# A change to a kernel

A Trainium2 kernel in raw Bass. Each change is traced through the code before it is run; then its result is given, and at the end why.

## The inputs

From the reference program:

~~~python
kernel_name = 'mk_gnn_resnorm_d1_gnn_r8_0db782'
_drawn_inputs = setup_inputs
def setup_inputs(seed: int=0):
    np.random.seed(seed)
    _w = jnp.asarray
    def _rec_inputs():
        import jax
        import jax.numpy as jnp
        _gk = jax.random.key(seed)
        x = -0.0001006 + 1 * jax.random.normal(jax.random.fold_in(_gk, 1), (6250, 96), jnp.float32)
        src = jax.random.randint(jax.random.fold_in(_gk, 2), (100000,), 0, 6250, jnp.int32)
        dst = jax.random.randint(jax.random.fold_in(_gk, 3), (100000,), 0, 6250, jnp.int32)
        _o = jnp.argsort(dst, stable=True)
        src = src[_o]
        dst = dst[_o]
        edge_attr_96 = 5.93493e-05 + 1.00006 * jax.random.normal(jax.random.fold_in(_gk, 11), (100000, 96), jnp.float32)
        return (x, src, dst, edge_attr_96)
    x, src, dst, edge_attr_96 = _rec_inputs()
    def _L0_gnn_setup():
        import jax, jax.numpy as jnp
        import numpy as np
        N_NODES = 6250
        N_EDGES = 100000
        IN_DIM = 96
        NUM_HEADS = 8
        HEAD_DIM = IN_DIM // NUM_HEADS
        key = jax.random.key(seed)
        ks = jax.random.split(key, 11)
        s = 1.0 / np.sqrt(IN_DIM)
        return {'x': jax.random.normal(ks[0], (N_NODES, IN_DIM), dtype=jnp.float32), 'edge_index': jax.random.randint(ks[1], (2, N_EDGES), 0, N_NODES, dtype=jnp.int64), 'edge_attr': jax.random.normal(ks[2], (N_EDGES, IN_DIM), dtype=jnp.float32), 'Wq': jax.random.normal(ks[3], (IN_DIM, IN_DIM), dtype=jnp.float32) * s, 'bq': jax.random.normal(ks[4], (IN_DIM,), dtype=jnp.float32) * s, 'Wk': jax.random.normal(ks[5], (IN_DIM, IN_DIM), dtype=jnp.float32) * s, 'bk': jax.random.normal(ks[6], (IN_DIM,), dtype=jnp.float32) * s, 'We': jax.random.normal(ks[7], (IN_DIM, IN_DIM), dtype=jnp.float32) * s, 'be': jax.random.normal(ks[8], (IN_DIM,), dtype=jnp.float32) * s, 'Wv': jax.random.normal(ks[9], (IN_DIM, IN_DIM), dtype=jnp.float32) * s, 'bv': jax.random.normal(ks[10], (IN_DIM,), dtype=jnp.float32) * s}
    _L0_gnn_all = _L0_gnn_setup()
    _L0_gnn_in = {k: v for k, v in _L0_gnn_all.items() if k in ('Wq', 'bq', 'Wk', 'bk', 'We', 'be', 'Wv', 'bv')}
    del _L0_gnn_all
    return {'x': x, 'src': src, 'dst': dst, 'edge_attr_96': edge_attr_96, 'L0_gnn_Wq': _L0_gnn_in['Wq'], 'L0_gnn_bq': _L0_gnn_in['bq'], 'L0_gnn_Wk': _L0_gnn_in['Wk'], 'L0_gnn_bk': _L0_gnn_in['bk'], 'L0_gnn_We': _L0_gnn_in['We'], 'L0_gnn_be': _L0_gnn_in['be'], 'L0_gnn_Wv': _L0_gnn_in['Wv'], 'L0_gnn_bv': _L0_gnn_in['bv']}
def setup_inputs(seed=0):
    import zlib
    import numpy as np
    out = dict(_drawn_inputs(seed))
    spreads = {}
    factors = {}
    for name, (base, spread) in spreads.items():
        noise = np.random.default_rng([zlib.crc32(name.encode()), seed]).standard_normal(out[name].shape)
        drawn = base * np.exp(spread * noise) if base else spread * noise
        out[name] = jnp.asarray(drawn.astype(out[name].dtype))
    for name, factor in factors.items():
        out[name] = (out[name] * factor).astype(out[name].dtype)
    return out
~~~

## The kernel

This version passes the check below. Parts that the changes do not touch are left out, as marked.

~~~python
import concourse.bass as bass
from concourse import mybir
from contextlib import ExitStack
P = 128
N = 6250
E = 100000
D = 96
H = 8
HD = D // H
DA = D + 1
T = 8
GE = T * P
NB = 96
TAIL_TILES = (8, 4, 2)
NG = NB + len(TAIL_TILES)
NW = -(-N // P)
NR = (NW + 1) * P
ML = D + H
EPS_Z = 1e-6
EPS_LN = 1e-5
U = 8
CLOSE = 2 * U
TABLE_PACE = {2: 6, 3: 14}
TURNS = NB // U
XG = 4
KV_CHUNKS = (4, 6, 10, 10, 8, 6, 4, 2)
Q_CHUNKS = (10, 10, 10, 10, 5, 5)
OT = NW
QB = 5
QW = 42
QR = 3 * QW
PW = 104
LEFT = 20
BG = 4
NBLK = NB // BG + 1
BC = 3
BW = BC * P
BT = 2 * BG
QRING = 4
EAR = 4
RELR = 2 * BG
NX = NR + 4 * P
BLOCK_STEPS = 11
BLOCK_PLACES = {(0, 1): 0, (0, 2): 1, (0, 3): 2, (0, 4): 3, (0, 5): 4, (1, 0): 5, (1, 1): 6, (2, 0): 7, (2, 1): 8, (2, 2): 9,
                (2, 3): 10, (2, 4): 11}
def chunked(sizes):
    return [(sum(sizes[:c]), size) for c, size in enumerate(sizes)]
def lap(r, k, ring):
    return (U // ring) * r + k // ring + 1
def gnn_program(nc, xT, xrows, src, dst_group, dst_tile, eaT, w_node, w_edge, out):
    f32, bf16, i32 = mybir.dt.float32, mybir.dt.bfloat16, mybir.dt.int32
    ALU, ACT, AX = mybir.AluOpType, mybir.ActivationFunctionType, mybir.AxisListType
    kv_table = nc.dram_tensor("kv_table", (NR, 2 * D), f32, kind="Internal").ap()
    q_table = nc.dram_tensor("q_table", (NR, 3 * D), bf16, kind="Internal").ap()
    rel_table = nc.dram_tensor("rel_table", (NG, GE), bf16, kind="Internal").ap()
    range_table = nc.dram_tensor("range_table", (2, NG, 2), f32, kind="Internal").ap()
    acc_table = nc.dram_tensor("acc_table", (NR, ML), f32, kind="Internal").ap()
    ctx = ExitStack()
    with ctx:
        def sb(name, shape, dt):
            return ctx.enter_context(nc.sbuf_tensor(name, shape, dt))
        def ps(name, shape, dt):
            return ctx.enter_context(nc.psum_tensor(name, shape, dt))
        sems = []
        def sem(name):
            sems.append(ctx.enter_context(nc.semaphore(name)))
            return sems[-1]
# ... lines 68 to 100 left out
        node_id = sb("node_id", [P, 1], f32)
        node_row = sb("node_row", [P, P], f32)
        idx = sb("idx", [P, NG * T], i32)
        ea = sb("ea", [DA, EAR, GE], f32)
        qwin = sb("qwin", [P, QRING, 2, D], bf16)
        place = sb("place", [P, 2, T, PW], f32)
        q_rest = place[:].rearrange("p s t c -> p (s t c)")[:, 0:2 * QB * D].rearrange("p (b j d) -> p b j d", b=2, j=QB)
        qke = sb("qke", [P, T, D], f32)
        logit = sb("logit", [P, T * H], f32)
        clipped = sb("clipped", [P, 2, T * H], f32)
        msg = sb("msg", [P, 2, T, ML], f32)
        accT = sb("accT", [ML, 2, BW], f32)
        accs = sb("accs", [QW, ML], f32)
        xb = sb("xb", [P, 2, BC, D], f32)
        xlast = sb("xlast", [P, 1, D], f32)
        yb = sb("yb", [P, BC, D], f32)
        ob = sb("ob", [P, 2, BC, D], f32)
        rzb = sb("rzb", [P, 2, BC, H], f32)
        bn = sb("bn", [P, BC, 6], f32)
        stat = sb("stat", [P, BC, 2], f32)
        spread = sb("spread", [P, 6, BC], f32)
        psE = ps("psE", [P, 2, 512], f32)
        psQ = ps("psQ", [P, 2, 512], f32)
        psA = ps("psA", [P, 512], f32)
        psT = ps("psT", [P, 2, 512], f32)
        psI = ps("psI", [P, 512], f32)
        ps_ids = psI[:, 0:P]
        kv_banks = [psE[:, 0], psE[:, 1], psA[:], psT[:, 0]]
        turn_banks, conv_banks = [psE[:, 1], psT[:, 0], psQ[:, 0], psQ[:, 1]], [psA[:], psT[:, 1]]
        q_banks = [psQ[:, 0], psQ[:, 1], psT[:, 1], psE[:, 0]]
        w_in, we_in, dst_in, ones_set = sem("w_in"), sem("we_in"), sem("dst_in"), sem("ones_set")
        xt_in = [sem(f"xt_in{c}") for c in range(len(KV_CHUNKS))]
        ids_made, ids_up, zero_set = sem("ids_made"), sem("ids_up"), sem("zero_set")
        kv_mm, kv_up, kv_out = sem("kv_mm"), sem("kv_up"), sem("kv_out")
        q_mm, q_hi, q_r, q_mid, q_up = sem("q_mm"), sem("q_hi"), sem("q_r"), sem("q_mid"), sem("q_up")
        q_out = sem("q_out")
        range_up, range_out, range_in = sem("range_up"), sem("range_out"), sem("range_in")
        tables_chain, tables_up, rel_out = sem("tables_chain"), sem("tables_up"), sem("rel_out")
        idx_in, idx_rest_in = sem("idx_in"), sem("idx_rest_in")
        xg_in = [sem(f"xg_in{i}") for i in range(XG)]
        turned, turned_up, conv_mm, conv_up = sem("turned"), sem("turned_up"), sem("conv_mm"), sem("conv_up")
        kv_in = [sem(f"kv_in{i}") for i in range(U)]
        ea_in = [sem(f"ea_in{i}") for i in range(EAR)]
        rel_in = [sem(f"rel_in{i}") for i in range(RELR)]
        qwin_in = [sem(f"qwin_in{i}") for i in range(QRING)]
        block_up, block_turned = sem("block_up"), sem("block_turned")
        xb_in = [sem(f"xb_in{i}") for i in range(2)]
        xlast_in, ob_out = sem("xlast_in"), sem("ob_out")
        block_steps, block_root = sem("block_steps"), sem("block_root")
        stats_seen = sem("stats_seen")
        window_up, acc_out = sem("window_up"), sem("acc_out")
        e_done, q_done, sum_done = sem("e_done"), sem("q_done"), sem("sum_done")
        pick_done, place_done = sem("pick_done"), sem("place_done")
        e_up, qe_done, t_done = sem("e_up"), sem("qe_done"), sem("t_done")
        qke_done, logit_done = sem("qke_done"), sem("logit_done")
        clip_done, msg_done = sem("clip_done"), sem("msg_done")
        wt_done = sem("wt_done")
        last_root = sem("last_root")
        log_done, fin_done = sem("log_done"), sem("fin_done")
        loads_begun, stores_begun = sem("loads_begun"), sem("stores_begun")
        def column(at):
            return max(0, sum(tiles(n) for n in range(at - at % BG, at)) * T - LEFT)
        def tiles(at):
            return TAIL_TILES[at - NB] if at >= NB else T
        def engine_turns(eng, body, unrolled):
            if unrolled:
                for at in range(NG + 1):
                    body(at // U, at % U, at)
                return
            for at in range(2 * U):
                body(at // U, at % U, at)
            with eng.Fori(2, TURNS - 1) as r:
                for k in range(U):
                    body(r, k, 2 * U + k)
            for at in range(NB - U, NG + 1):
                body(at // U, at % U, at)
        def edge_pass(first):
            def load_rel(sp, g, slot):
                sp.dma_start(rel[0:QR, slot],
                             rel_table[bass.ds(g, 1), :].broadcast_to([QR, GE])).then_inc(rel_in[slot], 16)
            def load_ea(sp, g, slot):
                sp.dma_start(ea[0:D, slot].unsqueeze(1),
                             eaT[bass.ds(g, 1)].rearrange("g d e -> d g e")).then_inc(ea_in[slot], 16)
            def window_rows(sp, g, count):
                return nc.values_load_multi_w_load_instructions(
                    qbase_int[0:1, bass.ds(2 * g, 2 * count)], engines=[sp.engine], min_val=0, max_val=NR - QW)[1]
            def load_windows(sp, slot, bases):
                for h in range(2):
                    sp.dma_start(qwin[0:QR, slot, h],
                                 q_table[bass.ds(bases[h], QW), :].rearrange("p (s d) -> (p s) d", s=3)
                                 ).then_inc(qwin_in[slot], 16)
            with nc.Block() as block:
                @block.sync
                def _(sp):
                    if first:
                        sp.dma_start(idx[:, 0:XG * T], src[:, 0:XG * T]).then_inc(idx_in, 16)
                        sp.dma_start(wn[:], w_node).then_inc(w_in, 16)
                        for c, (tile, size) in enumerate(chunked(KV_CHUNKS)):
                            cols = slice(tile * P, (tile + size) * P)
                            sp.dma_start(xt[0:D, cols], xT[:, cols]).then_inc(xt_in[c], 16)
                            if c == 1:
                                sp.dma_start(dstg[:], dst_group).then_inc(dst_in, 16)
                                sp.dma_start(dstp[:], dst_tile).then_inc(dst_in, 16)
                                sp.dma_start(idx[:, XG * T:], src[:, XG * T:]).then_inc(idx_rest_in, 16)
                        sp.dma_start(we[:], w_edge).then_inc(we_in, 16)
                        for c, (tile, size) in enumerate(chunked(KV_CHUNKS)):
# ... lines 207 to 213 left out
                            if c == 2:
                                sp.wait_ge(range_out, 16)
                                sp.dma_start(ranges_all[:].rearrange("p m c -> p (m c)"),
                                             range_table.rearrange("m g h -> (m g h)").unsqueeze(0)
                                             .broadcast_to([P, 4 * NG])).then_inc(range_in, 16)
                    sp.wait_ge(tables_up, 1)
                    sp.dma_start(rel_table, rel_group[:]).then_inc(rel_out, 16)
                    if first:
                        for c, (tile, size) in enumerate(chunked(Q_CHUNKS)):
                            if c == 0:
                                for g in range(EAR):
                                    load_ea(sp, g, g)
                            sp.wait_ge(q_up, (tile + size) // QB)
                            sp.dma_start(q_table[tile * P:(tile + size) * P, :].rearrange("(p t) f -> p t f", p=P),
                                         q_parts[:, tile:tile + size].rearrange("p t s d -> p t (s d)")
# ... lines 229 to 242 left out
                    def load_rows(q, half):
                        base = sp.value_load(block_int[0:1, bass.ds(q, 1)], min_val=0, max_val=NR - P)
                        sp.dma_start(xb[:, half].rearrange("p t d -> p (t d)"),
                                     xrows[bass.ds(base, BW), :].rearrange("(p t) d -> p (t d)", p=P)
                                     ).then_inc(xb_in[half], 16)
                    def store_rows(q, half, at):
                        base = sp.value_load(block_int[0:1, bass.ds(q, 1)], min_val=0, max_val=NR - P)
                        if at >= 3 * BG:
                            sp.wait_ge(ob_out, 16 * q)
                            sp.sem_inc(stores_begun, 1)
                        sp.wait_ge(fin_done, BC * q + BC)
                        sp.dma_start(out[bass.ds(base, BW), :].rearrange("(p t) d -> p (t d)", p=P),
                                     ob[:, half].rearrange("p t d -> p (t d)")).then_inc(ob_out, 16)
                    ahead = []
                    def loads(r, k, at):
# ... lines 258 to 261 left out
                        sp.sem_inc(loads_begun, 1)
                        if j == 0 and at + QRING < NG:
                            ahead[:] = window_rows(sp, g + QRING, min(BG, NG - at - QRING))
                        if at + QRING < NG:
# ... lines 266 to 269 left out
                            load_rel(sp, g + RELR, k % RELR)
                        if not first:
                            return
                        if j == 0 and at < NB:
                            if at >= 2 * BG:
                                sp.wait_ge(block_steps, BLOCK_STEPS * q - 2 * BLOCK_STEPS + 4)
                                sp.sem_inc(stores_begun, 1)
                            load_rows(q, half)
                        if j == 1 and at >= 2 * BG:
                            store_rows(q - 2, half, at)
                    engine_turns(sp, loads, first)
                    if first:
                        base = sp.value_load(block_int[0:1, bass.ds(NBLK - 1, 1)], min_val=0, max_val=NR - P)
                        sp.dma_start(xlast[:, 0], xrows[bass.ds(base, P), :]).then_inc(xlast_in, 16)
                        store_rows(NBLK - 2, (NBLK - 2) % 2, NG)
                        sp.wait_ge(ob_out, 16 * (NBLK - 1))
                        sp.wait_ge(fin_done, BC * (NBLK - 1) + 1)
                        sp.dma_start(out[bass.ds(base, P), :], ob[:, 0, 0]).then_inc(ob_out, 16)
                        sp.wait_ge(ob_out, 16 * NBLK)
                    else:
                        base = sp.value_load(block_int[0:1, bass.ds(0, 1)], min_val=0, max_val=NR - P)
                        sp.wait_ge(window_up, 1)
                        sp.dma_start(acc_table[bass.ds(base, QW), :], accs[:]).then_inc(acc_out, 16)
                        sp.wait_ge(acc_out, 16)
                @block.gpsimd
                def _(pool):
                    if first:
                        nc.gpsimd.iota(node_id[:], pattern=[[0, 1]], base=0, channel_multiplier=1,
                                       allow_small_or_imprecise_dtypes=True).then_inc(ids_made, 1)
                        nc.gpsimd.iota(node_row[:], pattern=[[1, P]], base=0, channel_multiplier=0,
                                       allow_small_or_imprecise_dtypes=True).then_inc(ids_made, 1)
                    def gathers(at):
                        if at >= U:
                            pool.wait_ge(msg_done, at - U + 1)
                        if first and at >= CLOSE:
                            pool.wait_ge(q_done, at - 1)
                        if first and at == 0:
                            pool.wait_ge(idx_in, 16)
                        if first and at in TABLE_PACE:
                            pool.wait_ge(kv_mm, TABLE_PACE[at])
                        if first and at == XG + 1:
                            pool.wait_ge(q_mm, NR // P // QB // 2)
                        if first and at == XG + 2:
                            pool.wait_ge(turned, XG)
                        if first and at == XG + 3:
                            pool.wait_ge(conv_mm, T // 4 * XG)
                        if first and at == XG:
                            pool.wait_ge(idx_rest_in, 16)
                            pool.wait_ge(kv_out, 16 * len(KV_CHUNKS))
                        k = at % U
                        for t in range(tiles(at)):
                            sources = bass.IndirectOffsetOnAxis(ap=idx[:, at * T + t:at * T + t + 1], axis=0)
                            if first and at < XG:
                                pool.indirect_dma_start(xg[:, k, t], None, xrows, sources).then_inc(xg_in[k], 16)
                            else:
                                pool.indirect_dma_start(kv[:, k, t], None, kv_table, sources
                                                        ).then_inc(kv_in[k], 16)
                    for at in range(NG):
                        gathers(at)
                    for s in range(U):
                        groups = len(range(s, NG, U)) - (1 if first and s < XG else 0)
                        missing = (T - TAIL_TILES[s]) if s < len(TAIL_TILES) else 0
                        pool.wait_ge(kv_in[s], 16 * (T * groups - missing))
                    if first:
                        for s in range(XG):
                            pool.wait_ge(xg_in[s], 16 * T)
                    nc.gpsimd.dma_reset()
                @block.tensor
                def _(pe):
                    if first:
                        pe.wait_ge(w_in, 16)
                        pe.wait_ge(ones_set, 1)
                        for c, (tile, size) in enumerate(chunked(KV_CHUNKS)):
                            pe.wait_ge(xt_in[c], 16)
                            nodes = xt[0:DA, tile * P:(tile + size) * P].rearrange("d (p t) -> d t p", t=size)
                            for t in range(0, size, 2):
                                n = (tile + t) // 2
                                if n >= 4:
                                    pe.wait_ge(kv_up, n - 3)
                                for j in range(2):
                                    last = nc.tensor.matmul(kv_banks[n % 4][:, j * 2 * D:(j + 1) * 2 * D],
                                                            nodes[:, t + j], wn[:, 0:2 * D],
                                                            start=True, stop=True)
                                last.then_inc(kv_mm, 1)
                        pe.wait_ge(kv_up, NR // P // 2)
                        for tile, size in chunked(Q_CHUNKS):
                            nodes = xt[0:DA, tile * P:(tile + size) * P].rearrange("d (p t) -> d t p", t=size)
                            for t in range(0, size, QB):
                                n = (tile + t) // QB
                                if n >= 4:
                                    pe.wait_ge(q_r, n - 3)
                                for j in range(QB):
                                    last = nc.tensor.matmul(q_banks[n % 4][:, j * D:(j + 1) * D],
                                                            nodes[:, t + j], wn[:, 2 * D:3 * D],
                                                            start=True, stop=True)
                                last.then_inc(q_mm, 1)
                        pe.wait_ge(we_in, 16)
                        pe.wait_ge(ones_set, 2)
                        pe.wait_ge(q_r, NR // P // QB)
                    def halves_of(at):
                        return [(h, min(GE // 2, tiles(at) * P - h * GE // 2)) for h in range(-(-tiles(at) * 2 // T))]
                    def edge_rows(r, k, at):
                        g = U * r + k
                        pe.wait_ge(ea_in[k % EAR], 16 * lap(r, k, EAR))
                        if at >= 1:
                            pe.wait_ge(qe_done, g)
                        for h, size in halves_of(at):
                            edge = h * GE // 2
                            last = nc.tensor.matmul(
                                psE[0:D, h, 0:size], we[:], ea[:, k % EAR, edge:edge + size], start=True, stop=True)
                        last.then_inc(e_done, 1)
                    def query_rows(r, k, at):
                        g = U * r + k
                        pe.wait_ge(qwin_in[k % QRING], 32 * lap(r, k, QRING))
                        pe.wait_ge(pick_done, g + 1)
                        for h, size in halves_of(at):
                            last = nc.tensor.matmul(
                                psQ[0:D, h, 0:size], qwin[0:QR, k % QRING, h],
                                pick[0:QR, k % 2, h * GE // 2:h * GE // 2 + size], start=True, stop=True)
                        last.then_inc(q_done, 1)
                    def to_rows(r, k, at):
                        g = U * r + k
                        pe.wait_ge(qe_done, g + 1)
                        for t in range(tiles(at)):
                            last = nc.tensor.transpose(psT[:, t % 2, t // 2 * D:(t // 2 + 1) * D],
                                                       qe[0:D, k % 2, t * P:(t + 1) * P], identity[0:D, 0:D])
                        last.then_inc(t_done, 1)
                    def turn_block(q, half, chunks):
                        pe.wait_ge(block_up, q + 1)
                        nodes = accT[:, half, 0:chunks * P].rearrange("f (p t) -> f t p", t=chunks)
                        for t in range(chunks):
                            last = nc.tensor.transpose(psA[:, t * ML:(t + 1) * ML], nodes[:, t], identity[0:ML, 0:ML])
                        last.then_inc(block_turned, 1)
                    def carry_column(q):
                        return nc.values_load_multi_w_load_instructions(
                            carry_int[0:1, bass.ds(q, 1)], engines=[mybir.EngineType.PE],
                            min_val=0, max_val=BW - 1)[1][0]
                    def products(r, k, at):
                        g = U * r + k
                        if first and BG <= at < NG and at % BG == 0:
                            turn_block(U // BG * r + k // BG - 1, 1 - k // BG, BC)
                        if at + 1 < NG:
                            to_rows(r, k + 1, at + 1)
                        if at + 2 < NG:
                            edge_rows(r, k + 2, at + 2)
                            query_rows(r, k + 2, at + 2)
                        if at < NG:
                            s = k % 2
                            if first and at % BG == 0:
                                if at >= BG:
                                    pe.wait_ge(block_steps, BLOCK_STEPS * (U // BG) * r + BLOCK_STEPS * (k // BG - 1) + 3)
                                nc.tensor.matmul(psA[0:ML, 0:BW], blank[:, 0:ML], blank[:], start=True, stop=False)
                                if at >= BG:
                                    nc.tensor.matmul(psA[0:ML, 0:1], identity[0:ML, 0:ML],
                                                     accT[:, 1 - k // BG, bass.ds(carry_column(U // BG * r + k // BG), 1)],
                                                     start=False, stop=False)
                            pe.wait_ge(msg_done, g + 1)
                            for t in range(tiles(at)):
                                if first:
                                    off = column(at)
                                    opens, closes = False, t == tiles(at) - 1 and (at % BG == BG - 1 or at == NG - 1)
                                else:
                                    off = 0
                                    opens, closes = at == 0 and t == 0, at == NG - 1 and t == tiles(at) - 1
                                last = nc.tensor.matmul(psA[0:ML, off:off + PW], msg[:, s, t], place[:, s, t],
                                                        start=opens, stop=closes)
                            last.then_inc(sum_done, 1)
                    if first:
                        pe.wait_ge(ids_up, 2)
                        for n in range(2 * XG):
                            pe.wait_ge(xg_in[n // 2], 16 * T)
                            if n >= 4:
                                pe.wait_ge(turned_up, n - 3)
                            for t in range(4):
                                last = nc.tensor.transpose(turn_banks[n % 4][0:D, t * P:(t + 1) * P],
                                                           xg[:, n // 2, 4 * (n % 2) + t], identity[:])
                            last.then_inc(turned, 1)
                        def convert(g):
                            turned_x = xt[0:DA, g * GE:(g + 1) * GE]
                            for b in range(T // 2):
                                n = T // 2 * g + b
                                if n >= 2:
                                    pe.wait_ge(conv_up, n - 1)
                                for j in range(2):
                                    last = nc.tensor.matmul(conv_banks[n % 2][:, j * 2 * D:(j + 1) * 2 * D],
                                                            turned_x[:, (2 * b + j) * P:(2 * b + j + 1) * P],
                                                            wn[:, 0:2 * D], start=True, stop=True)
                                last.then_inc(conv_mm, 1)
                        pe.wait_ge(turned_up, 2 * XG)
                    edge_rows(0, 0, 0)
                    if first:
# ... lines 461 to 463 left out
                    if first:
                        pe.wait_ge(conv_up, T // 2 * XG)
                    to_rows(0, 0, 0)
                    edge_rows(0, 1, 1)
# ... lines 468 to 471 left out
                    else:
                        pe.wait_ge(block_up, 1)
                        nc.tensor.transpose(psA[0:QW, 0:ML], accT[:, 0, 0:QW], identity[0:ML, 0:ML]
                                            ).then_inc(block_turned, 1)
                @block.scalar
                def _(act):
                    if first:
                        nc.scalar.preload_act_table_set("natural_log_exp_and_others")
                        for n in range(NR // P // 2):
                            act.wait_ge(kv_mm, n + 1)
                            nc.scalar.activation(
                                kv_stage[:, 2 * n:2 * n + 2],
                                kv_banks[n % 4][:, 0:4 * D].rearrange("p (j f) -> p j f", j=2), ACT.Copy
                            ).then_inc(kv_up, 1)
                    if first:
                        def leading(n):
                            act.wait_ge(q_mm, n + 1)
                            nc.scalar.activation(
                                q_parts[:, n * QB:(n + 1) * QB, 0],
                                q_banks[n % 4][:, 0:QB * D].rearrange("p (j f) -> p j f", j=QB), ACT.Copy,
                                scale=float(HD) ** -0.5).then_inc(q_hi, 1)
                        leading(0)
                        for n in range(NR // P // QB):
# ... lines 495 to 499 left out
                    if first:
                        for n in range(2 * XG):
                            act.wait_ge(turned, n + 1)
                            nc.scalar.activation(xt[0:D, n * 4 * P:(n + 1) * 4 * P], turn_banks[n % 4][0:D, :],
                                                 ACT.Copy).then_inc(turned_up, 1)
                    def block_rstd(q, count):
                        act.wait_ge(block_steps, BLOCK_STEPS * q + 7)
                        nc.scalar.activation(spread[:, 1, 0:count], spread[:, 0, 0:count], ACT.Ln).then_inc(log_done, 1)
                        act.wait_ge(log_done, q + 1)
                        nc.scalar.activation(spread[:, 2, 0:count], spread[:, 1, 0:count], ACT.Exp, scale=-0.5
                                             ).then_inc(block_root, 1)
                    def edges_up(r, k, at):
                        g = U * r + k
                        edges = tiles(at) * P
                        act.wait_ge(e_done, g + 1)
                        if at >= 2:
                            act.wait_ge(t_done, g - 1)
                        nc.scalar.activation(qe[0:D, k % 2, 0:edges], psE[0:D].rearrange("d b e -> d (b e)")[:, 0:edges],
                                             ACT.Copy).then_inc(e_up, 1)
                    def weights(r, k, at):
                        g = U * r + k
                        if first and BG <= at < NG and at % BG == 0:
                            act.wait_ge(sum_done, g)
                            nc.scalar.activation(accT[:, 1 - k // BG], psA[0:ML, 0:BW], ACT.Copy).then_inc(block_up, 1)
                        if at < NG:
                            act.wait_ge(clip_done, g + 1)
                            nt = tiles(at)
                            if at >= 2:
                                act.wait_ge(sum_done, g - 1)
                            nc.scalar.activation(msg[:, k % 2, 0:nt, D:ML],
                                                 clipped[:, k % 2, 0:nt * H].rearrange("p (t h) -> p t h", t=nt),
                                                 ACT.Exp).then_inc(wt_done, 1)
                        if at + 2 < NG:
                            edges_up(r, k + 2, at + 2)
                        if first and BG <= at < NG and at % BG == 1:
                            block_rstd(U // BG * r + k // BG - 1, BC)
                    edges_up(0, 0, 0)
                    if first:
                        act.wait_ge(kv_out, 16 * len(KV_CHUNKS))
                        for n in range(T // 2 * XG):
                            act.wait_ge(conv_mm, n + 1)
                            nc.scalar.activation(
                                kv[:, 2 * n // T, 2 * n % T:2 * n % T + 2],
                                conv_banks[n % 2][:, 0:4 * D].rearrange("p (j f) -> p j f", j=2), ACT.Copy
                            ).then_inc(conv_up, 1)
                        act.wait_ge(conv_up, T // 2 * XG)
                    edges_up(0, 1, 1)
                    engine_turns(act, weights, first)
                    if first:
                        act.wait_ge(sum_done, NG)
                        nc.scalar.activation(accT[:, 0, 0:P], psA[0:ML, 0:P], ACT.Copy).then_inc(block_up, 1)
                        block_rstd(NBLK - 1, 1)
                    else:
                        act.wait_ge(sum_done, NG)
                        nc.scalar.activation(accT[:, 0, 0:QW], psA[0:ML, 0:QW], ACT.Copy).then_inc(block_up, 1)
                        act.wait_ge(block_turned, 1)
                        nc.scalar.activation(accs[:], psA[0:QW, 0:ML], ACT.Copy).then_inc(window_up, 1)
                @block.vector
                def _(dve):
                    chained = [0]
                    def link(ins):
                        chained[0] += 1
                        ins.then_inc(tables_chain, 1)
                        dve.wait_ge(tables_chain, chained[0])
                    if first:
                        nc.vector.memset(xt[D:DA, :], 1.0).then_inc(ones_set, 1)
                        dve.wait_ge(ids_made, 2)
                        nc.vector.tensor_copy(ps_ids, node_row[:]).then_inc(ids_up, 1)
                        nc.vector.tensor_scalar(identity[:], node_row[:], node_id[:], None, ALU.is_equal
                                                ).then_inc(ids_up, 1)
                        nc.vector.memset(blank[:], 0.0).then_inc(zero_set, 1)
                        nc.vector.memset(ea[D:DA], 1.0).then_inc(ones_set, 1)
                        dve.wait_ge(dst_in, 32)
                        halves = dstg[:].rearrange("g (h e) -> g h e", h=2)
                        nc.vector.tensor_reduce(ranges[:, 0:2], halves, AX.X, ALU.min)
                        nc.vector.tensor_scalar(third[:, 0:1], node_id[:], 171.0, None, ALU.mult)
                        link(nc.vector.scalar_tensor_tensor(out=dst_masked, in0=dstg[:], scalar=float(N),
                                                            in1=dstg[:], op0=ALU.is_lt, op1=ALU.mult))
                        nc.vector.tensor_scalar(third[:, 1:2], third[:, 0:1], 9, None, ALU.logical_shift_right)
                        link(nc.vector.tensor_reduce(ranges[:, 2:4], dst_masked.rearrange("g (h e) -> g h e", h=2),
# ... lines 580 to 653 left out
                    if first:
                        def remainder(n):
                            dve.wait_ge(q_hi, n + 1)
                            if n >= 2:
                                dve.wait_ge(q_up, n - 1)
                            nc.vector.scalar_tensor_tensor(
                                out=q_rest[:, n % 2],
                                in0=q_banks[n % 4][:, 0:QB * D].rearrange("p (j f) -> p j f", j=QB),
                                scalar=float(HD) ** -0.5, in1=q_parts[:, n * QB:(n + 1) * QB, 0],
                                op0=ALU.mult, op1=ALU.subtract).then_inc(q_r, 1)
                        remainder(0)
                        for n in range(NR // P // QB):
                            if n + 1 < NR // P // QB:
                                remainder(n + 1)
                            dve.wait_ge(q_mid, n + 1)
                            nc.vector.tensor_tensor(q_parts[:, n * QB:(n + 1) * QB, 2], q_rest[:, n % 2],
                                                    q_parts[:, n * QB:(n + 1) * QB, 1],
                                                    ALU.subtract).then_inc(q_up, 1)
                    def make_pick(r, k, at):
                        g = U * r + k
                        dve.wait_ge(rel_in[k % RELR], 16 * lap(r, k, RELR))
                        if at >= 2:
                            dve.wait_ge(q_done, g - 1)
                        nc.vector.tensor_scalar(pick[0:QR, k % 2], rel[0:QR, k % RELR], query_id[0:QR], None,
                                                ALU.is_equal).then_inc(pick_done, 1)
                    def make_place(r, k, at):
                        g = U * r + k
                        nt = tiles(at)
                        if at >= 2:
                            dve.wait_ge(sum_done, g - 1)
                        nc.vector.tensor_tensor(
                            place[:, k % 2, 0:nt], ps_ids[:, 0:PW].unsqueeze(1).broadcast_to([P, nt, PW]),
                            rel_tile[:, bass.ds(g * T, nt)].unsqueeze(2).broadcast_to([P, nt, PW]),
                            ALU.is_equal).then_inc(place_done, 1)
                    def make_qe(r, k, at):
                        g = U * r + k
                        edges = tiles(at) * P
                        dve.wait_ge(q_done, g + 1)
                        dve.wait_ge(e_up, g + 1)
                        nc.vector.tensor_tensor(
                            qe[0:D, k % 2, 0:edges], psQ[0:D].rearrange("d b e -> d (b e)")[:, 0:edges],
                            qe[0:D, k % 2, 0:edges], ALU.mult).then_inc(qe_done, 1)
                    def block_step(n, q, half, count, rows_in, lap_of_rows):
                        if n == 0:
                            dve.wait_ge(block_turned, q + 1)
                        elif n < BLOCK_STEPS:
                            dve.wait_ge(block_steps, BLOCK_STEPS * q + n)
                        sums = psA[:, 0:count * ML].rearrange("p (t f) -> p t f", t=count)
                        y, held, rz = yb[:, 0:count], slice(0, count), rzb[:, :, 0:count]
                        if n == 0:
                            last = nc.vector.tensor_scalar(rz[:, 0], sums[:, :, D:ML], EPS_Z, None, ALU.add)
# ... lines 705 to 738 left out
                        else:
                            dve.wait_ge(block_steps, BLOCK_STEPS * q + BLOCK_STEPS)
                            for t in range(count):
                                nc.vector.tensor_scalar(ob[:, half, t], yb[:, t], stat[:, t, 0:1], spread[:, 5, t:t + 1],
                                                        ALU.subtract, ALU.mult).then_inc(fin_done, 1)
                    def arithmetic(r, k, at):
                        if at == NG:
# ... lines 746 to 748 left out
                        nt = tiles(at)
                        def between(place):
                            step = BLOCK_PLACES.get((at % BG, place))
                            if not first or at < BG or step is None:
                                return
                            if step == BLOCK_STEPS and at >= 3 * BG:
                                dve.wait_ge(ob_out, 16 * (U // BG) * r + 16 * (k // BG) - 32)
                            block_step(step, U // BG * r + k // BG - 1, 1 - k // BG, BC, xb_in[1 - k // BG], r + k // BG)
# ... lines 757 to 759 left out
                        else:
                            fills = r if first and k < XG else r + 1
                            dve.wait_ge(kv_in[k], 16 * (T * fills - (T - nt)))
                        by_bank = dict(b=2, t=nt // 2)
                        nc.vector.tensor_tensor(
                            qke[:, 0:nt].rearrange("p (t b) d -> p b t d", **by_bank),
                            psT[:, :, 0:nt // 2 * D].rearrange("p b (t d) -> p b t d", d=D),
                            kv[:, k, 0:nt, 0:D].rearrange("p (t b) d -> p b t d", **by_bank),
                            ALU.mult).then_inc(qke_done, 1)
                        if 0 < at < NG - 1:
                            make_qe(r, k + 1, at + 1)
                        between(0)
                        dve.wait_ge(qke_done, g + 1)
                        nc.vector.tensor_reduce(logit[:, 0:nt * H],
                                                qke[:, 0:nt].rearrange("p t (h d) -> p (t h) d", h=H), AX.X, ALU.add).then_inc(logit_done, 1)
                        between(1)
                        if at >= 2:
                            dve.wait_ge(wt_done, g - 1)
                        dve.wait_ge(logit_done, g + 1)
                        nc.vector.tensor_scalar(clipped[:, s, 0:nt * H], logit[:, 0:nt * H], -5.0, 5.0, ALU.max,
                                                ALU.min).then_inc(clip_done, 1)
                        between(2)
                        if at + 1 < NG:
                            make_place(r, k + 1, at + 1)
                        between(3)
                        if at >= 2:
                            dve.wait_ge(sum_done, g - 1)
                        dve.wait_ge(wt_done, g + 1)
                        nc.vector.tensor_tensor(
                            msg[:, s, 0:nt, 0:D].rearrange("p t (h d) -> p t h d", h=H),
                            kv[:, k, 0:nt, D:2 * D].rearrange("p t (h d) -> p t h d", h=H),
                            msg[:, s, 0:nt, D:ML].unsqueeze(3).broadcast_to([P, nt, H, HD]), ALU.mult).then_inc(msg_done, 1)
                        between(4)
                        if at == 0:
                            make_qe(r, k + 1, at + 1)
                        if at + 3 < NG:
                            make_pick(r, k + 3, at + 3)
                        between(5)
                    for g in range(2):
                        make_pick(0, g, g)
                    make_place(0, 0, 0)
                    make_qe(0, 0, 0)
                    make_pick(0, 2, 2)
                    engine_turns(dve, arithmetic, first)
                    if first:
                        for n in range(BLOCK_STEPS + 1):
                            block_step(n, NBLK - 1, 0, 1, xlast_in, 1)
        def next_pass():
            nc.all_engine_barrier(sems_to_clear=range(sems[0].num, sems[-1].num + 1))
        def all_outputs():
# ... lines 810 to 817 left out
            with nc.Block() as block:
                @block.sync
                def _(sp):
                    sp.dma_start(hsum, acc_table[0:NW * P, :].rearrange("(p t) f -> p t f", p=P)).then_inc(w_in, 16)
                    sp.dma_start(xr, xrows[0:NW * P, :].rearrange("(p t) f -> p t f", p=P)).then_inc(we_in, 16)
                    sp.wait_ge(fin_done, 1)
                    sp.dma_start(out[0:NW * P, :].rearrange("(p t) f -> p t f", p=P), y).then_inc(kv_out, 16)
                    sp.wait_ge(kv_out, 16)
                @block.scalar
                def _(act):
                    act.wait_ge(log_done, 1)
                    nc.scalar.activation(y2, y, ACT.Square).then_inc(last_root, 1)
                    act.wait_ge(log_done, 2)
                    nc.scalar.activation(st[:, 3], st[:, 2], ACT.Sqrt).then_inc(last_root, 1)
                @block.vector
                def _(dve):
                    chained = [0]
                    def link(ins):
                        chained[0] += 1
                        ins.then_inc(tables_chain, 1)
                        dve.wait_ge(tables_chain, chained[0])
# ... lines 839 to 856 left out
                    nc.vector.tensor_tensor(y, y, st[:, 4].unsqueeze(2).broadcast_to([P, OT, D]),
                                            ALU.mult).then_inc(fin_done, 1)
        dst_stats = sb("dst_stats", [P, 5, OT], f32)
        edge_pass(True)
# ... lines 861 to 867 left out
def kernel(x, src, dst, edge_attr_96, L0_gnn_Wq, L0_gnn_bq, L0_gnn_Wk, L0_gnn_bk, L0_gnn_We, L0_gnn_be,
# ... lines 869 to 900 left out
    args = [nc.dram_tensor(n, a.shape, mybir.dt.from_np(a.dtype), kind="ExternalInput").ap()
            for n, a in arrays.items()]
    out = nc.dram_tensor("out", (NX, D), mybir.dt.float32, kind="ExternalOutput").ap()
# ... lines 904 to 907 left out
~~~

## The check

Each version is built for the chip and then run in the instruction-level simulator with its race detector on. The run must end, and the outputs must be finite and agree with the reference within bounds. A version can fail by a data race, a semaphore race, a deadlock, NaN or inf, wrong values, a read of memory that it has not written, or a refusal by the build. The simulator fills memory that was never written with NaN and refuses most reads of bytes that still belong to an earlier tile.

## Change 1, to the kernel above

~~~diff
--- before.py
+++ after.py
@@ -20,7 +20,6 @@
 EPS_LN = 1e-5
 U = 8
 CLOSE = 2 * U
-TABLE_PACE = {2: 6, 3: 14}
 TURNS = NB // U
 XG = 4
 KV_CHUNKS = (4, 6, 10, 10, 8, 6, 4, 2)
@@ -113,7 +112,6 @@
         accs = sb("accs", [QW, ML], f32)
         xb = sb("xb", [P, 2, BC, D], f32)
         xlast = sb("xlast", [P, 1, D], f32)
-        yb = sb("yb", [P, BC, D], f32)
         ob = sb("ob", [P, 2, BC, D], f32)
         rzb = sb("rzb", [P, 2, BC, H], f32)
         bn = sb("bn", [P, BC, 6], f32)
@@ -124,7 +122,9 @@
         psA = ps("psA", [P, 512], f32)
         psT = ps("psT", [P, 2, 512], f32)
         psI = ps("psI", [P, 512], f32)
-        ps_ids = psI[:, 0:P]
+        ps_ids = psI[:, 0:PW]
+        yb = psI[:, PW:PW + BC * D].rearrange("p (t d) -> p t d", t=BC)
+        weight = psI[:, PW + BC * D:PW + BC * D + T * H]
         kv_banks = [psE[:, 0], psE[:, 1], psA[:], psT[:, 0]]
         turn_banks, conv_banks = [psE[:, 1], psT[:, 0], psQ[:, 0], psQ[:, 1]], [psA[:], psT[:, 1]]
         q_banks = [psQ[:, 0], psQ[:, 1], psT[:, 1], psE[:, 0]]
@@ -279,9 +279,9 @@
                             store_rows(q - 2, half, at)
                     engine_turns(sp, loads, first)
                     if first:
+                        store_rows(NBLK - 2, (NBLK - 2) % 2, NG)
                         base = sp.value_load(block_int[0:1, bass.ds(NBLK - 1, 1)], min_val=0, max_val=NR - P)
                         sp.dma_start(xlast[:, 0], xrows[bass.ds(base, P), :]).then_inc(xlast_in, 16)
-                        store_rows(NBLK - 2, (NBLK - 2) % 2, NG)
                         sp.wait_ge(ob_out, 16 * (NBLK - 1))
                         sp.wait_ge(fin_done, BC * (NBLK - 1) + 1)
                         sp.dma_start(out[bass.ds(base, P), :], ob[:, 0, 0]).then_inc(ob_out, 16)
@@ -305,14 +305,6 @@
                             pool.wait_ge(q_done, at - 1)
                         if first and at == 0:
                             pool.wait_ge(idx_in, 16)
-                        if first and at in TABLE_PACE:
-                            pool.wait_ge(kv_mm, TABLE_PACE[at])
-                        if first and at == XG + 1:
-                            pool.wait_ge(q_mm, NR // P // QB // 2)
-                        if first and at == XG + 2:
-                            pool.wait_ge(turned, XG)
-                        if first and at == XG + 3:
-                            pool.wait_ge(conv_mm, T // 4 * XG)
                         if first and at == XG:
                             pool.wait_ge(idx_rest_in, 16)
                             pool.wait_ge(kv_out, 16 * len(KV_CHUNKS))
@@ -564,7 +556,7 @@
                     if first:
                         nc.vector.memset(xt[D:DA, :], 1.0).then_inc(ones_set, 1)
                         dve.wait_ge(ids_made, 2)
-                        nc.vector.tensor_copy(ps_ids, node_row[:]).then_inc(ids_up, 1)
+                        nc.vector.tensor_copy(ps_ids, node_row[:, 0:PW]).then_inc(ids_up, 1)
                         nc.vector.tensor_scalar(identity[:], node_row[:], node_id[:], None, ALU.is_equal
                                                 ).then_inc(ids_up, 1)
                         nc.vector.memset(blank[:], 0.0).then_inc(zero_set, 1)
@@ -682,7 +674,7 @@
                         if at >= 2:
                             dve.wait_ge(sum_done, g - 1)
                         nc.vector.tensor_tensor(
-                            place[:, k % 2, 0:nt], ps_ids[:, 0:PW].unsqueeze(1).broadcast_to([P, nt, PW]),
+                            place[:, k % 2, 0:nt], ps_ids.unsqueeze(1).broadcast_to([P, nt, PW]),
                             rel_tile[:, bass.ds(g * T, nt)].unsqueeze(2).broadcast_to([P, nt, PW]),
                             ALU.is_equal).then_inc(place_done, 1)
                     def make_qe(r, k, at):
~~~

### Trace

1. The diff, hunk by hunk.
 - `TABLE_PACE` is deleted.
 - The SBUF tensor `yb` is deleted.
 - `ps_ids` narrows from `psI[:, 0:P]` to `psI[:, 0:PW]`. `yb` becomes a view of `psI` from column PW. `weight` is a new view of `psI` after it.
 - In the sync tail, `store_rows(NBLK - 2, ...)` moves ahead of the last `base` load and the `xlast` DMA.
 - In `gathers`, four waits go: two on `kv_mm` through the table, and one each on `q_mm`, `turned` and `conv_mm`.
 - The vector copy into `ps_ids` takes `node_row[:, 0:PW]`.
 - `make_place` reads `ps_ids` without the extra slice.

2. Deleted name. `TABLE_PACE` had its uses in `gathers`, and the same diff removes them. No printed line still names it.

3. Layout of `psI`, which is [128, 512] f32 (2048 bytes, one bank). `ps_ids` takes columns 0..103. `yb` takes BC * D = 3 * 96 = 288 columns, 104..391. `weight` takes T * H = 64 columns, 392..455. The last is below 512 and the three ranges are disjoint. Byte offsets are 416 for `yb` and 1568 for `weight`, both multiples of 4. The PSUM total is unchanged: psE 2, psQ 2, psA 1, psT 2, psI 1, which makes 8 banks. SBUF shrinks by 1152 bytes per partition.

4. Is `weight` read before any write? No printed line reads or writes it, and the diff adds no use. An unused view costs nothing.

5. Are the ids complete? `nc.vector.tensor_copy(ps_ids, node_row[:, 0:PW])` has [128, 104] on both sides, and `node_row` is filled with 128 columns by iota before `dve.wait_ge(ids_made, 2)`. `make_place` broadcasts [128, 104] to [128, nt, 104] and writes `place[:, k % 2, 0:nt]`, whose last dimension is PW = 104. The old code read only those 104 columns there, so columns 104..127 lose no printed reader. `identity` comes from `node_row` and `node_id`, so the PE transposes still have all 128 columns.

6. Does any other engine touch the `psI` bank? The Trainium skill's PSUM page says that two different engines on one bank and quadrant at once collide, even at disjoint columns. The printed users of `psI` are the vector copy, `make_place` and `block_step`, all on VectorE. The bank lists `kv_banks`, `turn_banks`, `conv_banks` and `q_banks` name psE, psA, psT and psQ only. ACT in `block_rstd` reads and writes `spread`, not `yb`. The store DMA reads `ob`, and GpSimd names neither. So one engine owns this bank.

7. Are the operands of `yb` legal? It is fp32, so the 4-byte write rule holds. The same page says that a VectorE instruction takes at most one tensor input from PSUM, with the second read as zeros. The danger is an instruction that reads `sums` (psA) together with `y`. The printed ends are safe: step 0 reads `sums` and writes `rz[:, 0]` in SBUF; step 11 reads `yb[:, t]` with the scalars `stat` and `spread` from SBUF, and writes `ob` in SBUF. Lines 705 to 738, which hold steps 1 to 10, are left out.

8. What do the printed waits tell about those steps? PE reopens psA after `BLOCK_STEPS * q' + 3`, so `sums` is finished with by step 2. SP reloads `xb` after `+ 4`, so the rows are consumed by step 3. ACT starts its root after `+ 7`. This is consistent with writing `y` from `sums` and `rz` by step 2 and adding rows from SBUF in step 3. That keeps `sums` and `y` from being paired as inputs, though the lines themselves are unseen. Nothing printed shows two PSUM inputs.

9. Order on `yb`. Each step n from 1 to 10 waits for `block_steps` at 11q + n, and step 11 waits for 11q + 11, so every write is complete before its reader. For the next block, step 0 waits for `block_turned` q + 2, and the overwrite, in step 2 on the reading above, waits for `block_steps` at 11(q + 1) + 2, raised by a vector instruction that comes after the reads of step 11. Moving the storage leaves all these waits in place. The first block writes the view before reading it, on the reading above. Slicing `yb[:, 0:count]` and `yb[:, t]` works on the rearranged [128, 3, 96] view; with count 1 it is [128, 1, 96].

10. Can the sync tail deadlock? NB = 96, BG = 4, NBLK = 25, NG = 99. `store_rows(23, 1, 99)` waits for `ob_out` 368 and `fin_done` 3 * 23 + 3 = 72. Store 22 is issued at at = 97 (j = 1, q = 24, q - 2 = 22), which brings `ob_out` to 16 * 23 = 368. Block 23 ends at at = 98: r = 12, k = 2, block number 2 * 12 + 0 - 1 = 23, place (2, 4), step 11. Its wait is `ob_out` 384 + 0 - 32 = 352, which stores 0..21 supply. So `fin_done` reaches 72 inside the vector turns, with no need of `xlast`.

11. Who waits for `xlast_in`? It is passed only to the tail loop `block_step(n, NBLK - 1, 0, 1, xlast_in, 1)`, after `engine_turns`. That block comes after block 23's step 11, so there is no cycle: vector finishes 23, SP stores it, SP loads `xlast`, vector continues 24, SP waits for `fin_done` 73. Lines 746 to 748, which begin with the at = NG body, are unseen, but that body follows at = 98 and so cannot withhold count 72.

12. Does the swap break `ob` or `base`? Block 24 writes `ob[:, 0, 0]`, the half that store 22 read. SP now issues the `xlast` load only after `ob_out` 368, so passing `xlast_in` also proves store 22 complete; the order grows stronger. `store_rows` has its own local `base`, and the tail's `base` is now loaded after it and still names block 24. The final out store still waits for `ob_out` 384. The first moved-order load reads only `xrows`, an input.

13. Did the removed gather waits protect memory? For at 0..3 the gathers write `xg[:, k]` from `xrows`. The waits at 2 and 3 asked for 6 and 14 of the 25 `kv_mm`, while at 0 and 1 had no such wait. PE reads xg only after `xg_in[n // 2]` at 128, and each slot is written once. xg's allocation lies in lines 68 to 100, left out, so an alias cannot be seen.

14. For at 5..7 the gathers write kv slots 5, 6, 7. The removed counts were `q_mm` 5 of 10, `turned` 4 of 8 and `conv_mm` 8 of 16: halfway marks that cover no complete producer. What the gathers do need remains: `kv_out` 16 * 8 = 128 and `idx_rest_in` at XG, passed earlier on the same queue. ACT's conversion fills slots 0..3 only, n = 0..15 with `2 * n // T`. The refill of slot 0 at at = 8 waits for `msg_done` 1, and at = 16 still waits for `q_done` 15.

15. Do counts change? No increment was removed with the waits. `kv_mm`, `q_mm`, `turned` and `conv_mm` keep their other waiters on ACT, and `kv_in` totals are unchanged. The second pass never had these waits, since each was under `first`.

16. Weighing. No printed line yields a certain fault. The riskiest new access is `yb` in PSUM: collision is closed by VectorE being the bank's only printed user, and lifetime by `dve.wait_ge(block_steps, BLOCK_STEPS * q + n)`. The residue is a two-PSUM-input instruction in the hidden steps or a hidden alias of xg. The forecast is that the version passes.

Verdict before the run: it passes the check (chance of passing: 86 in 100).

### Result

The version passed the check. It also gave the right result on a Trainium2 chip.

## Why change 1 passed

A near version failed with a data race:

~~~text
PsumBankConflict: PSUM bank conflict (core 0): Activation WRITE(psI) and the earlier DVE READ(psI) both use PSUM bank 7, partitions 0-31, and nothing orders them: the earlier instruction is DVE instruction #79 and engine Activation is only synchronized with DVE instructions through #78.
Prior Instruction I-11180 : DVE TensorTensor out=[dt.float32@place_set+832:[[1664, 128], [1, 832]]] in=[dt.float32@psI_set:[[512, 128], [0, 8], [1, 104]], dt.bfloat16@rel_tile_set+8:[[792, 128], [1, 8], [0, 104]]] op=AluOpType.is_equal  update:S[place_done]++1
[cut]
~~~

From that version to this one (the hunks that bear on the fault; 7 others are left out):

~~~diff
--- before.py
+++ after.py
@@ -529,9 +519,7 @@
                             if at >= 2:
                                 act.wait_ge(sum_done, g - 1)
-                            nc.scalar.activation(weight[:, 0:nt * H], clipped[:, k % 2, 0:nt * H],
-                                                 ACT.Exp).then_inc(wt_done, 1)
                             nc.scalar.activation(msg[:, k % 2, 0:nt, D:ML],
                                                  clipped[:, k % 2, 0:nt * H].rearrange("p (t h) -> p t h", t=nt),
-                                                 ACT.Exp).then_inc(z_done, 1)
+                                                 ACT.Exp).then_inc(wt_done, 1)
                         if at + 2 < NG:
                             edges_up(r, k + 2, at + 2)
@@ -793,6 +781,5 @@
                             msg[:, s, 0:nt, 0:D].rearrange("p t (h d) -> p t h d", h=H),
                             kv[:, k, 0:nt, D:2 * D].rearrange("p t (h d) -> p t h d", h=H),
-                            weight[:, 0:nt * H].rearrange("p (t h) -> p t h", t=nt).unsqueeze(3)
-                            .broadcast_to([P, nt, H, HD]), ALU.mult).then_inc(msg_done, 1)
+                            msg[:, s, 0:nt, D:ML].unsqueeze(3).broadcast_to([P, nt, H, HD]), ALU.mult).then_inc(msg_done, 1)
                         between(4)
                         if at == 0:
~~~

Most easily broken was the sharing of the `psI` bank, now holding `ps_ids`, `yb` and the unused `weight`. The PSUM skill page sets the rule: two engines on one bank and quadrant collide even at disjoint columns, so separate column ranges protect nothing.

The near version broke the bank rule, though the columns of its ACT write are not printed. Its ACT line `nc.scalar.activation(weight[:, 0:nt * H], clipped[:, k % 2, 0:nt * H]` wrote `psI`. The message names a DVE read with `[1, 104]`, output `place_set+832` and `rel_tile_set+8`: `make_place` for group 1, slot 1 (8 × 104 = 832). It is DVE #79, and ACT was ordered only through #78. Likely #78 is the `clip_done` instruction of group 0, which ACT's `act.wait_ge(clip_done, g + 1)` covers; `make_place(r, k + 1, at + 1)` follows it on VectorE.

Here ACT writes its Exp to `msg[:, k % 2, 0:nt, D:ML]` in SBUF, and the DVE multiply reads the weights from `msg`. Every printed user of `psI` is VectorE. Steps 1 to 10 of a block are ordered by `dve.wait_ge(block_steps, BLOCK_STEPS * q + n)`, and step 11 by its own wait for `BLOCK_STEPS * q + BLOCK_STEPS`.

The removed Pool waits protected nothing printed: `kv_out` and `idx_rest_in` still guard the table gathers. The swapped tail needs `fin_done` 72, which block 23 reaches at `at` = 98.

The trace in hindsight. The forecast was right. Step 6 decided it: bank sharing judged by engine, not by column, which is the rule the near run broke. Step 10's counts recompute: `ob_out` 368, `fin_done` 72, `ob_out` 352.

Step 1 is false in "four waits go: two on `kv_mm` through the table, and one each on `q_mm`, `turned` and `conv_mm`": that list makes five executed waits, from four `wait_ge` statements.

Steps 7 and 8 rested on the left-out part of `block_step`, with step 8 a reading from waits; step 13 left an `xg` alias open. The simulator pass and the right chip result speak against a harmful two-PSUM-input instruction or alias, for this input; the hidden lines remain unseen.

To carry over. When a buffer is moved into a PSUM bank that already holds another, list every engine that touches any column of that bank and find the wait that orders each cross-engine pair; disjoint columns do not help.
